# A change to a kernel

A Trainium2 kernel in raw Bass. Each change is traced through the code before it is run; then its result is given, and at the end why.

## The inputs

From the reference program:

~~~python
kernel_name = 'mk_decoder_preln_d1_seqx_r8_916a0b'
~~~

The reference program's inputs, by name, type and shape:

~~~text
x: float32 [4, 256, 256]
ctx_512: float32 [4, 256, 64]
L0_attn_W_in: float32 [4640, 256]
L0_attn_conv_w: float32 [4352, 4]
L0_attn_conv_b: float32 [4352]
L0_attn_D: float32 [32]
L0_attn_z_bias: float32 [256]
L0_attn_W_out: float32 [256, 256]
L0_xattn_W: float32 [1, 128]
L0_xattn_b: float32 [1]
L0_ffn_Wr: float32 [256, 7]
L0_ffn_br: float32 [7]
L0_ffn_gate_bias: float32 [7]
L0_ffn_Wup: float32 [7, 256, 256]
L0_ffn_bup: float32 [7, 256]
L0_ffn_Wgate: float32 [7, 256, 256]
L0_ffn_bgate: float32 [7, 256]
L0_ffn_Wdown: float32 [7, 256, 256]
L0_ffn_bdown: float32 [7, 256]
L0_ffn_Wsu: float32 [256, 256]
L0_ffn_bsu: float32 [256]
L0_ffn_Wsg: float32 [256, 256]
L0_ffn_bsg: float32 [256]
L0_ffn_Wsd: float32 [256, 256]
L0_ffn_bsd: float32 [256]
~~~

## The kernel

This version passes the check below. Parts that the changes do not touch are left out, as marked.

~~~python
from contextlib import ExitStack
import concourse.bass as bass
from concourse import mybir
P = 128
F32 = mybir.dt.float32
F32R = mybir.dt.float32r
I32 = mybir.dt.int32
BF16 = mybir.dt.bfloat16
ALU = mybir.AluOpType
ACT = mybir.ActivationFunctionType
AX = mybir.AxisListType
NSEQ, SEQ, DM = 4, 256, 256
T = NSEQ * SEQ // P
HALF = 512
KD = DM // P
NH, HD, NS = 32, 8, 64
PAIRS = NH // 2
TAPS = 4
# ... lines 19 to 22 left out
ZA = DM + NH
NE = 8
NR = 7
TOPK = 2
EPS = 1e-5
ROOT_GUESS = 0x5F3759DF - 2**31
P_SEM = 0.6
NEG = -1e30
CTX = 64
BLOCK = 16
STEP0, STEPS = 32, P // BLOCK - 1
def decoder_layer(nc, x, ctx_in, W_in, conv_w, conv_b, D, z_bias, W_out, xw, xb, Wr, br, gate_bias,
                  Wup, bup, Wgate, bgate, Wdown, bdown, Wsu, bsu, Wsg, bsg, Wsd, bsd, out):
    x_v = x.rearrange("b (c p) d -> p (b c) d", p=P)
# ... lines 37 to 43 stand in the diff
        def sem(name):
# ... lines 45 to 52 stand in the diff
        stats = sb("stats", [P, 2 * T, 6])
        mv = sb("mv", [P, 2 * T, 2])
        var = sb("var", [P, 2 * T])
        bits = sb("bits", [P, 2 * T], I32)
        rstd = sb("rstd", [P, 2 * T])
        nt0 = sb("nt0", [P, 2 * T])
        nt1 = sb("nt1", [P, 2 * T])
        shift = sb("shift", [P, T])
        uth = sb("uth", [P, KD, T * P], F32R)
        utl = sb("utl", [P, KD, T * P], F32R)
        xtok = sb("xtok", [P, T, DM])
        xsd = sb("xsd", [P, NSEQ, DM])
        xn = sb("xn", [P, T, DM])
        zT = sb("zT", [P, KD, T * P])
# ... lines 67 to 79 stand in the diff
        wth = [parts[:, i, :].rearrange("p (a k c) -> p a k c", a=2, k=KD) for i in range(2)]
        wtl = [parts[:, 2 + i, :].rearrange("p (a k c) -> p a k c", a=2, k=KD) for i in range(2)]
        conv = [sb(f"conv{i}", [P, 2, T * P]) for i in range(2)]
        taps = [sb(f"taps{i}", [P, 2, TAPS]) for i in range(2)]
        tap_b = [sb(f"tap_b{i}", [P, 2]) for i in range(2)]
        cl = [sb(f"cl{i}", [STEP0 + STEPS, 2, P], BF16) for i in range(2)]
        with ExitStack() as scan:
            cr = [scan.enter_context(nc.sbuf_tensor(f"cr{i}", [STEP0 + STEPS, 2, T, P], BF16)) for i in range(2)]
# ... lines 88 to 93 left out
        btok = sb("btok", [P, NSEQ, P])
        state = sb("state", [P, NSEQ, 2, HD])
# ... lines 96 to 103 stand in the diff
        wi_wj = sb("wi_wj", [CTX, 2])
        wj_rep = sb("wj_rep", [CTX, P])
        xbb = sb("xbb", [P, 1])
# ... lines 107 to 112 left out
        b_rows = sb("b_rows", [2 * NE, DM])
        b_cols = sb("b_cols", [P, NE, 2, KD])
        eb = [sb(f"eb{i}", [P, 2, KD]) for i in range(2)]
        bd = sb("bd", [NE, DM])
# ... lines 117 to 133 left out
        wo_raw = ew_raw[0][:, 2, :].rearrange("p (a d) -> p a d", a=2)
        ctx_raw = ew_raw[1][:, 0, :].rearrange("p (t d) -> p t d", t=T)
# ... lines 136 to 141 stand in the diff
            return zT[:, v // 2, HALF * (v % 2):HALF * (v % 2 + 1)]
        x_in = [sem(f"x_in{i}") for i in range(2)]
        w_in = [sem(f"w_in{i}") for i in range(2)]
        taps_in = [sem(f"taps_in{i}") for i in range(2)]
# ... lines 146 to 168 stand in the diff
        proj_done, acc_first, tap_done = sem("proj_done"), sem("acc_first"), sem("tap_done")
        expo_done, exp_done, cb_done = sem("expo_done"), sem("exp_done"), sem("cb_done")
# ... lines 171 to 212 left out
        def _(sp):
# ... lines 214 to 217 left out
            def load_w(m, q):
                at_least(sp, w_turned, m - 1)
                sp.dma_start(w_raw[q][:], rows(W_in, m)).then_inc(w_in[q], 16)
            def load_taps(m, q):
                at_least(sp, tap_done, 12 * (m - 1))
                sp.dma_start(taps[q][:], rows(conv_w, m)).then_inc(taps_in[q], 16)
                for j in range(2):
                    sp.dma_start(tap_b[q][:, j:j + 1], rows(conv_b.unsqueeze(1), m)[:, j, :]).then_inc(taps_in[q], 16)
            def load_cum(m, q):
                at_least(sp, expo_done, 4 * (m - 2))
                for s in range(3):
                    sp.dma_start(cl[q][T * s:T * s + T, :, :],
                                 cum_dram[s, bass.ds(2 * T * (m - 1), 2 * T), :]
                                 .rearrange("(j t) k -> t j k", j=2)).then_inc(cum_in[q], 16)
                sp.dma_start(cr[q][24:27, :, :, :].rearrange("s j t k -> s (j t k)"),
                             cum_dram[:, bass.ds(2 * T * (m - 1), 2 * T), :]
                             .rearrange("s r k -> s (r k)")).then_inc(cum_in[q], 16)
# ... lines 235 to 244 stand in the diff
                for i in range(4):
                    src = yev[q][32 * i:32 * i + 2 * HD, :].rearrange("p (h t) -> p h t", h=2)[:, h, :]
                    dst = yi[c0:c0 + 2 * HD, k, :].rearrange("p (h b c t) -> p h b c t", h=2, b=2, c=2)
                    sp.dma_start(dst[:, h, i // 2, i % 2, :], src).then_inc(landed, 16)
            for i in range(2):
                sp.dma_start(xres[:, 4 * i:4 * i + 4, :], x_v[:, 4 * i:4 * i + 4, :]).then_inc(x_in[i], 16)
            load_w(0, 0)
            sp.dma_start(wz_rawz, W_in[C_Z:C_Z + DM, :].rearrange("(a p) d -> p a d", p=P)).then_inc(wz_in, 16)
# ... lines 253 to 288 stand in the diff
                    load_cum(n + 1, 1 - q)
                if n > 1:
# ... lines 291 to 317 left out
            for i in range(4):
                sp.wait_ge(acc_done, T * (NE - 1) + 2 * i + 2)
# ... lines 320 to 322 left out
        def _(pool):
            steps = [0]
            def link(ins):
                steps[0] += 1
                ins.then_inc(const_chain, 1)
                pool.wait_ge(const_chain, steps[0])
# ... lines 329 to 338 stand in the diff
            for q in range(2):
# ... lines 340 to 366 stand in the diff
                    pool.tensor_copy(xp[q][:, :, j, HD * j:HD * (j + 1)], xtok[:, :, bass.ds(c0 + HD * j, HD)])
                pool.tensor_copy(xs[q][:], xsd[:, :, bass.ds(c0, 2 * HD)]).then_inc(xp_done, 1)
# ... lines 369 to 377 stand in the diff
            for b in range(NSEQ):
                ins = pool.tensor_tensor(by_head(xsd[:, b, :]), by_head(xtok[:, 2 * b, :]),
# ... lines 380 to 382 left out
            def decay_c(n, k, q):
                pool.wait_ge(ecx_in[q], 32 * (k + q))
                pool.wait_ge(tap_done, 12 * n + 12)
                at_least(pool, inter_done, n - 1)
                odd = conv[q][:, 1, :].rearrange("p (b c t) -> p b c t", b=NSEQ, c=2)[:, :, 1, :]
                pool.tensor_tensor(ce[:], odd, ecx[q][:], ALU.mult).then_inc(ce_done, 1)
# ... lines 389 to 421 left out
        def _(act):
            steps = [0]
            def link(ins):
                steps[0] += 1
                ins.then_inc(act_chain, 1)
                act.wait_ge(act_chain, steps[0])
# ... lines 428 to 431 left out
            def split_w(m, q):
                act.wait_ge(w_turned, m + 1)
                at_least(act, proj_done, 4 * (m - 1))
                act.copy(parts[:, q, :], bank[6][:]).then_inc(wth_done, 1)
            def first_tap(m, k, q, u):
                act.wait_ge(proj_done, 4 * m + u + 1)
                if u == 0:
                    act.wait_ge(taps_in[q], 48 * (k + 1))
                j, h = u // 2, u % 2
                act.activation(conv[q][:, j, HALF * h:HALF * (h + 1)], bank[u % 2][:], ACT.Identity,
                               bias=tap_b[q][:, j:j + 1], scale=taps[q][:, j, TAPS - 1:TAPS]).then_inc(acc_first, 1)
            def normalise(c, tiles, rounds):
                act.wait_ge(norm_done, rounds)
                for i, t in enumerate(tiles):
                    act.activation(xn[:, t, :], xres[:, t, :], ACT.Identity, bias=nt1[:, c + i:c + i + 1],
                                   scale=rstd[:, c + i:c + i + 1]).then_inc(xn2_done, 1)
# ... lines 448 to 495 stand in the diff
                         bank[2 + i][:].rearrange("p (b d) -> p b d", b=2)).then_inc(pair_read, 1)
# ... lines 497 to 506 stand in the diff
                act.activation(zgate(v), zgate(v), ACT.Copy, bias=0.5, scale=0.5).then_inc(zgate_done, 1)
            def pairwise(u):
                act.wait_ge(pair_read, 3)
                for t in ((1, 3), (5, 7), (0, 2), (4, 6))[u]:
                    if t == 0:
                        act.wait_ge(sig_done, 4)
                    act.activation(sig[:, t, :], sig[:, t - t % 2, :], ACT.Tanh, scale=0.5,
                                   bias=si[:, t:t + 1]).then_inc(sig_done, 1)
# ... lines 515 to 593 left out
            def expert(e, k, q):
# ... lines 595 to 621 left out
                for v in range(4):
                    act.wait_ge(gate2_done, 4 * e + v + 1)
                    at_least(act, el_done, 4 * (e - 1) + v + 1)
                    act.activation(e32[:, v, :], bank[v][:], ACT.Silu,
                                   bias=eb[q][:, 1, v % 2:v % 2 + 1]).then_inc(silu2_done, 1)
                    if v:
                        round_e(v - 1)
                    if first and v == 0:
                        for i in range(2):
                            act.wait_ge(prob_turned, i + 1)
                            act.copy(probT[:, HALF * i:HALF * (i + 1)], bank[4 + i][0:NE, :]).then_inc(prob_read, 1)
# ... lines 633 to 635 left out
        def _(dve):
            steps = [0]
            def link(ins):
# ... lines 639 to 651 stand in the diff
                link(dve.tensor_scalar(rstd[:, s].bitcast(I32), bits[:, s], -1, ROOT_GUESS, ALU.mult, ALU.add))
                h, e = nt0, nt1
                link(dve.scalar_tensor_tensor(out=h[:, s], in0=rstd[:, s], scalar=0.5, in1=var[:, s],
                                              op0=ALU.mult, op1=ALU.mult))
                for i in range(3):
                    link(dve.tensor_tensor(e[:, s], h[:, s], rstd[:, s], ALU.mult))
                    if i < 2:
                        dve.scalar_tensor_tensor(out=h[:, s], in0=e[:, s], scalar=1.5, in1=h[:, s],
# ... lines 660 to 667 stand in the diff
                    dve.tensor_scalar(xn[:, t, :], xres[:, t, :], mv[:, c, 0:1], rstd[:, c:c + 1],
                                      ALU.subtract, ALU.mult).then_inc(xn_done, 1)
            def rest_turned(i, b):
                h, k = i % 4 // 2, i % 2
                s = slice(HALF * h, HALF * (h + 1))
                dve.wait_ge(uth_done, i + 1)
                dve.tensor_tensor(utl[:, k, s], bank[b][:], f32(uth[:, k, s]), ALU.subtract).then_inc(utl_done, 1)
            def rest_w(m, q):
                dve.wait_ge(wth_done, m + 1)
                dve.tensor_tensor(parts[:, 2 + q, :], bank[6][:],
                                  f32(parts[:, q, :]), ALU.subtract).then_inc(wtl_done, 1)
            def other_taps(m, q, u, ds=range(1, TAPS)):
                j, h = u // 2, u % 2
                src = bank[u % 2][:].rearrange("p (b l) -> p b l", b=2)
                dst = conv[q][:, j, HALF * h:HALF * (h + 1)].rearrange("p (b l) -> p b l", b=2)
                if ds[0] == 1:
                    dve.wait_ge(acc_first, 4 * m + u + 1)
                for d in ds:
                    if d > 1:
                        dve.wait_ge(tap_done, 3 * (4 * m + u) + d - 1)
                    dve.scalar_tensor_tensor(
                        out=dst[:, :, d:SEQ], in0=src[:, :, 0:SEQ - d], scalar=taps[q][:, j, TAPS - 1 - d:TAPS - d],
                        in1=dst[:, :, d:SEQ], op0=ALU.mult, op1=ALU.add).then_inc(tap_done, 1)
# ... lines 691 to 736 stand in the diff
                    dve.wait_ge(z_gated, 4)
                for q in range(2):
# ... lines 739 to 741 left out
                c = slice(HALF * half, HALF * (half + 1))
                dve.tensor_tensor(yi[:, k, c], yi[:, k, c], yD[:, k, c], ALU.add).then_inc(y_sum, 1)
# ... lines 744 to 750 stand in the diff
                dve.tensor_tensor(wrl[:, :, 0:NR], wr_raw[:, :, 0:NR], f32(wrh[:, :, 0:NR]),
                                  ALU.subtract).then_inc(wr_done, 1)
            def rest_weights(e, q, j):
                dve.wait_ge(ewh_done, 3 * e + j + 1)
                dve.tensor_tensor(ewl[q][:, j, :, :].rearrange("p k d -> p (k d)"), ew_raw[q][:, j, :],
                                  f32(ewh[q][:, j, :, :].rearrange("p k d -> p (k d)")), ALU.subtract).then_inc(ewl_done, 1)
# ... lines 757 to 763 stand in the diff
                            other_taps(n + 1, 1 - q, 1)
# ... lines 765 to 767 left out
                    dve.scalar_tensor_tensor(out=g[b][:], in0=dec[b][:], scalar=1.0, in1=bank[2 + b][:],
                                             op0=ALU.min, op1=ALU.mult).then_inc(g_done, 1)
# ... lines 770 to 814 left out
            rest_turned(7, 7)
# ... lines 816 to 822 stand in the diff
                me = bg[:].unsqueeze(3).to_broadcast([P, T, NR, NR])
# ... lines 824 to 879 left out
        def _(pe):
            def three(dst, passes, n):
                for k in range(n):
                    for i, (left, right) in enumerate(passes(k)):
                        ins = pe.matmul(dst, left, right, start=(k == 0 and i == 0), stop=(k == n - 1 and i == 2))
                return ins
            def turn_w(m, k, q, waits):
                pe.wait_ge(w_in[q], 16 * (k + 1))
                waits()
                for j in range(2):
                    for d in range(KD):
                        c = (2 * j + d) * P
                        ins = pe.transpose(bank[6][:, c:c + P], w_raw[q][:, j, d * P:(d + 1) * P], ident[:])
                ins.then_inc(w_turned, 1)
# ... lines 894 to 906 left out
            def project(m, q, u):
                for i in range(3 * KD):
                    project_pass(m, q, u, i)
# ... lines 910 to 919 left out
            def keep_warm(b, operand, count):
                for _ in range(count):
                    pe.matmul(bank[b][:, 0:operand.shape[1]], operand[:, 0:P], operand, start=True, stop=True)
# ... lines 923 to 925 left out
            for k in range(KD):
                for j in range(2):
                    pe.transpose(bank[4 + k][:, j * P:(j + 1) * P], wz_rawz[:, j, k * P:(k + 1) * P], ident[:])
                pe.transpose(bank[4 + k][:, DM:ZA], wz_rawa[:, k * P:(k + 1) * P], ident[0:NH, 0:NH]).then_inc(wz_turned, 1)
# ... lines 930 to 932 left out
            turn_w(1, 0, 1, lambda: pe.wait_ge(wtl_done, 1))
            def project_z(v):
                c, h = slice(P * (v // 2), P * (v // 2 + 1)), slice(HALF * (v % 2), HALF * (v % 2 + 1))
                three(bank[2 + v][:], lambda k: [(wzh[:, k, c], uth[:, k, h]), (wzh[:, k, c], utl[:, k, h]),
                                                 (wzl[:, k, c], uth[:, k, h])], KD).then_inc(z_done, 1)
# ... lines 938 to 977 stand in the diff
                        col = (2 * t + c) * P
# ... lines 979 to 1000 stand in the diff
            pe.wait_ge(wj_done, 1)
            for i in range(2):
                pe.matmul(bank[2 + i][:], wj_rep[:], ctxT[:, HALF * i:HALF * (i + 1)], start=True, stop=True).then_inc(pair_done, 1)
# ... lines 1004 to 1015 stand in the diff
                if u == 0:
                    pe.wait_ge(xp_done, n)
                    at_least(pe, y_read, n - 1)
                first = u == 0 or (isinstance(n, int) and n == PAIRS and u == 2)
# ... lines 1020 to 1185 left out
            def logits(i):
# ... lines 1187 to 1189 left out
                three(bank[4 + i][0:NE, :], lambda k: [(wrh[:, k, :], uth[:, k, s]), (wrh[:, k, :], utl[:, k, s]),
                                                       (wrl[:, k, :], uth[:, k, s])], KD).then_inc(lg_done, 1)
# ... lines 1192 to 1196 left out
            def turn_prob():
                pe.wait_ge(prob_done, 1)
                for i in range(2):
                    for t in range(4):
                        ins = pe.transpose(bank[4 + i][0:NE, t * P:(t + 1) * P], prob[:, 4 * i + t, :], ident[:])
# ... lines 1202 to 1207 stand in the diff
                        ins = pe.matmul(bank[4 + i][:, DM * t:DM * (t + 1)], probT[:, tt * P:(tt + 1) * P], bd[:],
                                        start=True, stop=True)
# ... lines 1210 to 1253 left out
~~~

## The check

Each version is built for the chip and then run in the instruction-level simulator with its race detector on. The run must end, and the outputs must be finite and agree with the reference within bounds. A version can fail by a data race, a semaphore race, a deadlock, NaN or inf, wrong values, a read of memory that it has not written, or a refusal by the build. The simulator fills memory that was never written with NaN and refuses most reads of bytes that still belong to an earlier tile.

## Change 1, to the kernel above

~~~diff
--- before.py
+++ after.py
@@ -37,7 +37,7 @@
     out_v = out.rearrange("b (c p) d -> p (b c) d", p=P)
     ctx_v = ctx_in.rearrange("b (c p) d -> p (b c) d", p=P)
     cum_dram = nc.dram_tensor("cum_dram", (3, NH * T, P), BF16, kind="Internal").ap()
-    ecum_dram = nc.dram_tensor("ecum_dram", (NH * T, P), F32, kind="Internal").ap()
+    ecum_dram = nc.dram_tensor("ecum_dram", (NH * NSEQ, P), F32, kind="Internal").ap()
     with ExitStack() as stack:
         def sb(name, shape, dt=F32):
             return stack.enter_context(nc.sbuf_tensor(name, shape, dt))
@@ -45,8 +45,8 @@
             return stack.enter_context(nc.semaphore(name))
         bank = [stack.enter_context(nc.psum_tensor(f"bank{i}", [P, HALF], F32)) for i in range(8)]
         ident = sb("ident", [P, P])
-        neg_tri = sb("neg_tri", [P, P])
-        neg_ones = sb("neg_ones", [P, P])
+        tab = sb("tab", [STEP0 + STEPS, P])
+        carry = sb("carry", [P, 2 * P])
         causal = sb("causal", [P, P])
         earlier = sb("earlier", [P, NR, NR])
         xres = sb("xres", [P, T, DM])
@@ -67,13 +67,13 @@
         yD = sb("yD", [P, KD, T * P])
         yi = sb("yi", [P, KD, T * P])
         sig = sb("sig", [P, T, DM])
-        a_log = sb("a_log", [P, T, NH])
-        neg_abs = sb("neg_abs", [P, T, NH])
-        dts = sb("dts", [P, NH, T])
-        cum = sb("cum", [P, NH, T])
-        cumT = sb("cumT", [P, 2, P])
-        cpartsT = sb("cpartsT", [P, 3, 2, P], BF16)
-        ecumT = sb("ecumT", [P, 2, P])
+        soft = sb("soft", [P, 2 * P])
+        dts = sb("dts", [P, 2 * P])
+        cum = sb("cum", [P, 2 * P])
+        crest = sb("crest", [P, 2 * P])
+        cparts = sb("cparts", [P, 3, 2 * P], BF16)
+        ecum = sb("ecum", [P, P])
+        sdecT = sb("sdecT", [P, P])
         sdec = sb("sdec", [P, NSEQ, NH])
         w_raw = [sb(f"w_raw{i}", [P, 2, DM]) for i in range(2)]
         parts = sb("parts", [P, 8, HALF], F32R)
@@ -96,8 +96,9 @@
         ecx = [sb(f"ecx{i}", [P, NSEQ, P]) for i in range(2)]
         ce = sb("ce", [P, NSEQ, P])
         yev = [sb(f"yev{i}", [P, 2 * P]) for i in range(2)]
-        wzh = sb("wzh", [P, KD, ZA], F32R)
-        wzl = sb("wzl", [P, KD, ZA], F32R)
+        wzh = sb("wzh", [P, KD, DM], F32R)
+        wzl = sb("wzl", [P, KD, DM], F32R)
+        wa = sb("wa", [P, KD, NH])
         zbc = sb("zbc", [P, KD])
         dcol = sb("dcol", [P, KD])
         woT = sb("woT", [P, KD, DM])
@@ -136,6 +137,10 @@
         ctxT = ew_raw[1][0:CTX, 1:3, :].rearrange("p a n -> p (a n)")
         def f32(ap):
             return ap.bitcast(F32)
+        def rows_wide():
+            return tab[0:STEP0, 0:T].unsqueeze(1).unsqueeze(3).to_broadcast([STEP0, 2, T, P])
+        def steps_wide():
+            return tab[STEP0:STEP0 + STEPS, :].unsqueeze(1).unsqueeze(1).to_broadcast([STEPS, 2, T, P])
         def zgate(v):
             return ew_raw[1][:, v, :] if v < 3 else w_raw[1][:].rearrange("p a d -> p (a d)")
         def z_part(v):
@@ -146,23 +151,24 @@
         cum_in = [sem(f"cum_in{i}") for i in range(2)]
         ew_in = [sem(f"ew_in{i}") for i in range(2)]
         wz_in, wo_in, ctx_sm_in = sem("wz_in"), sem("wo_in"), sem("ctx_sm_in")
-        small_in = sem("small_in")
+        small_in, zb_in, brow_in = sem("small_in"), sem("zb_in"), sem("brow_in")
         cum_out, y_out = sem("cum_out"), sem("y_out")
         ecum_out, d_in = sem("ecum_out"), sem("d_in")
         ecx_in = [sem(f"ecx_in{i}") for i in range(2)]
         yev_out = [sem(f"yev_out{i}") for i in range(2)]
         y16_out = [sem(f"y16_out{i}") for i in range(2)]
         const_chain, const_done = sem("const_chain"), sem("const_done")
+        cr1_done, cr0_done = sem("cr1_done"), sem("cr0_done")
         dve_chain, act_chain = sem("dve_chain"), sem("act_chain")
+        mv_done, root_done = sem("mv_done"), sem("root_done")
         norm_done, xn_done, xn2_done = sem("norm_done"), sem("xn_done"), sem("xn2_done")
         ut_turned, uth_done, utl_done = sem("ut_turned"), sem("uth_done"), sem("utl_done")
         w_turned, wth_done, wtl_done = sem("w_turned"), sem("wth_done"), sem("wtl_done")
         wz_turned, wzh_done, wzl_done = sem("wz_turned"), sem("wzh_done"), sem("wzl_done")
-        z_done, z_read, a_done, a_read = sem("z_done"), sem("z_read"), sem("a_done"), sem("a_read")
-        nabs_done, sp_done, dt_done = sem("nabs_done"), sem("sp_done"), sem("dt_done")
-        cum_done, cum_read, cexp_done = sem("cum_done"), sem("cum_read"), sem("cexp_done")
-        cumT_done, cpart_done = sem("cumT_done"), sem("cpart_done")
-        x_turned, x_read, y_init, ecumT_done = sem("x_turned"), sem("x_read"), sem("y_init"), sem("ecumT_done")
+        z_done, z_read, a_done = sem("z_done"), sem("z_read"), sem("a_done")
+        sp_done, dt_done, cum_done, cpart_done = sem("sp_done"), sem("dt_done"), sem("cum_done"), sem("cpart_done")
+        sdecT_done, sdec_turned, cexp_done = sem("sdecT_done"), sem("sdec_turned"), sem("cexp_done")
+        x_turned, x_read, y_init, ecum_done = sem("x_turned"), sem("x_read"), sem("y_init"), sem("ecum_done")
         misc_turned, misc_read, wj_done = sem("misc_turned"), sem("misc_read"), sem("wj_done")
         ctx_turned, ctx_read = sem("ctx_turned"), sem("ctx_read")
         pair_done, pair_read = sem("pair_done"), sem("pair_read")
@@ -235,10 +241,9 @@
             def load_ecx(m, q):
                 at_least(sp, ce_done, m - 2)
                 for j in range(2):
-                    row = T * (2 * (m - 1) + j)
+                    row = NSEQ * (2 * (m - 1) + j)
                     sp.dma_start(ecx[q][NS * j:NS * (j + 1), :, :],
-                                 ecum_dram[row:row + T, :].rearrange("(b c) k -> c b k", c=2)[1]
-                                 .partition_broadcast(NS)).then_inc(ecx_in[q], 16)
+                                 ecum_dram[row:row + NSEQ, :].partition_broadcast(NS)).then_inc(ecx_in[q], 16)
             def place_y(n, q, halves, landed):
                 c0, k = 2 * HD * ((n - 1) % (PAIRS // 2)), (n - 1) // (PAIRS // 2)
                 h = slice(halves[0], halves[-1] + 1)
@@ -253,36 +258,42 @@
             sp.dma_start(wz_rawa, W_in[C_A:C_A + NH, :]).then_inc(wz_in, 16)
             load_w(1, 1)
             load_taps(0, 0)
+            with nc.allow_non_contiguous_dma(reason="256 values"):
+                sp.dma_start(zbc[:], z_bias.rearrange("(k p) -> p k", p=P)).then_inc(zb_in, 16)
+            sp.dma_start(xbb[:], xb.partition_broadcast(P)).then_inc(zb_in, 16)
             load_taps(1, 1)
-            sp.dma_start(wo_raw, W_out.rearrange("(a p) d -> p a d", p=P)).then_inc(wo_in, 16)
+            load_w(2, 0)
             sp.dma_start(ctx_raw, ctx_v).then_inc(ctx_sm_in, 16)
             with nc.allow_non_contiguous_dma(reason="128 values"):
                 sp.dma_start(wi_wj[:], xw.rearrange("a (j p) -> p (a j)", j=2)).then_inc(ctx_sm_in, 16)
-            with nc.allow_non_contiguous_dma(reason="256 values"):
-                sp.dma_start(zbc[:], z_bias.rearrange("(k p) -> p k", p=P)).then_inc(small_in, 16)
-            sp.dma_start(xbb[:], xb.partition_broadcast(P)).then_inc(small_in, 16)
-            load_w(2, 0)
+            sp.dma_start(wo_raw, W_out.rearrange("(a p) d -> p a d", p=P)).then_inc(wo_in, 16)
             with nc.allow_non_contiguous_dma(reason="256 values"):
                 for d in range(HD):
                     sp.dma_start(dcol[d::HD, :], D.rearrange("(k h) -> h k", k=KD)).then_inc(d_in, 16)
             for dst, src in ((b_rows[0:NR, :], bup), (b_rows[NR:NE, :], bsu.unsqueeze(0)),
-                             (b_rows[NE:NE + NR, :], bgate), (b_rows[NE + NR:2 * NE, :], bsg.unsqueeze(0)),
-                             (bd[0:NR, :], bdown), (bd[NR:NE, :], bsd.unsqueeze(0)),
+                             (b_rows[NE:NE + NR, :], bgate), (b_rows[NE + NR:2 * NE, :], bsg.unsqueeze(0))):
+                sp.dma_start(dst, src).then_inc(brow_in, 16)
+            load_w(3, 1)
+            sp.wait_ge(cpart_done, 1)
+            for b in range(NSEQ):
+                sp.dma_start(cum_dram.rearrange("s (h b c) k -> b h s (c k)", b=NSEQ, c=2)[b],
+                             cparts[NH * b:NH * (b + 1), :, :]).then_inc(cum_out, 16)
+            sp.wait_ge(ecum_done, 1)
+            for b in range(NSEQ):
+                sp.dma_start(ecum_dram.rearrange("(h b) k -> b h k", b=NSEQ)[b],
+                             ecum[NH * b:NH * (b + 1), :]).then_inc(ecum_out, 16)
+            sp.wait_ge(const_done, 2)
+            sp.wait_ge(cr1_done, 2)
+            sp.wait_ge(cum_out, 16 * NSEQ)
+            load_cum(1, 1)
+            sp.wait_ge(ecum_out, 16 * NSEQ)
+            load_ecx(1, 1)
+            load_taps(2, 0)
+            for dst, src in ((bd[0:NR, :], bdown), (bd[NR:NE, :], bsd.unsqueeze(0)),
                              (brb[:, 0, :], br.partition_broadcast(P)), (brb[:, 1, :], gate_bias.partition_broadcast(P)),
                              (wr_raw[:, :, 0:NR], Wr.rearrange("(k p) e -> p k e", p=P))):
                 sp.dma_start(dst, src).then_inc(small_in, 16)
-            load_w(3, 1)
-            load_taps(2, 0)
-            sp.wait_ge(cpart_done, 1)
-            sp.dma_start(cum_dram.rearrange("s (c p) k -> p s c k", p=P), cpartsT[:]).then_inc(cum_out, 16)
-            sp.wait_ge(ecumT_done, 1)
-            sp.dma_start(ecum_dram.rearrange("(c p) k -> p c k", p=P), ecumT[:]).then_inc(ecum_out, 16)
-            sp.wait_ge(cum_out, 16)
-            sp.wait_ge(const_done, 2)
-            load_cum(1, 1)
-            sp.wait_ge(ecum_out, 16)
-            load_ecx(1, 1)
-            sp.wait_ge(const_done, 3)
+            sp.wait_ge(cr0_done, 2)
             for n in range(1, PAIRS + 1):
                 q = n % 2
                 if n < PAIRS:
@@ -329,10 +340,23 @@
             link(pool.memset(ident[:], 0.0))
             pool.affine_select(out=ident[:], in_=ident[:], compare_op=ALU.not_equal, fill=1.0,
                                base=0, pattern=[[-1, P]], channel_multiplier=1).then_inc(const_done, 1)
-            link(pool.memset(neg_ones[:], -1.0))
-            link(pool.affine_select(out=neg_tri[:], in_=neg_ones[:], compare_op=ALU.is_ge, fill=0.0,
-                                    base=0, pattern=[[1, P]], channel_multiplier=-1))
-            link(pool.memset(earlier[:], 1.0))
+            rows, steps_of = tab[0:STEP0, 0:T], tab[STEP0:STEP0 + STEPS, :]
+            link(pool.memset(rows, 0.0))
+            link(pool.memset(steps_of, NEG))
+            for s in range(3):
+                link(pool.affine_select(out=rows, in_=rows, compare_op=ALU.not_equal, fill=-1.0, base=-T * s,
+                                        pattern=[[-1, T]], channel_multiplier=1))
+            link(pool.affine_select(out=steps_of, in_=steps_of, compare_op=ALU.is_ge, fill=0.0, base=0,
+                                    pattern=[[1, P]], channel_multiplier=-BLOCK))
+            link(pool.affine_select(out=steps_of, in_=steps_of, compare_op=ALU.is_ge, fill=0.0, base=BLOCK - 1,
+                                    pattern=[[-1, P]], channel_multiplier=BLOCK))
+            pool.memset(earlier[:], 1.0).then_inc(const_done, 1)
+            for q in (1, 0):
+                link(pool.memset(cl[q][:], 1.0))
+                link(pool.affine_select(out=cl[q][STEP0:STEP0 + STEPS, :, :], in_=cl[q][STEP0:STEP0 + STEPS, :, :],
+                                        compare_op=ALU.is_ge, fill=0.0, base=-BLOCK,
+                                        pattern=[[0, 2], [1, P]], channel_multiplier=-BLOCK))
+            pool.wait_ge(xn_done, 4)
             link(pool.affine_select(out=earlier[:], in_=earlier[:], compare_op=ALU.is_gt, fill=0.0,
                                     base=0, pattern=[[1, NR], [-1, NR]], channel_multiplier=0))
             link(pool.memset(state[:], 0.0))
@@ -340,27 +364,12 @@
                 link(pool.memset(xp[q][:], 0.0))
             link(pool.memset(prob[:], 1.0))
             link(pool.memset(causal[:], 1.0))
-            link(pool.affine_select(out=causal[:], in_=causal[:], compare_op=ALU.is_ge, fill=0.0,
-                                    base=0, pattern=[[1, P]], channel_multiplier=-1))
-            for q in (1, 0):
-                link(pool.memset(cl[q][:], 1.0))
-                link(pool.memset(cr[q][0:STEP0, :, :, :], 0.0))
-                link(pool.memset(cr[q][STEP0:STEP0 + STEPS, :, :, :], NEG))
-                link(pool.affine_select(out=cl[q][STEP0:STEP0 + STEPS, :, :], in_=cl[q][STEP0:STEP0 + STEPS, :, :],
-                                        compare_op=ALU.is_ge, fill=0.0, base=-BLOCK,
-                                        pattern=[[0, 2], [1, P]], channel_multiplier=-BLOCK))
-                step = cr[q][STEP0:STEP0 + STEPS, :, :, :]
-                link(pool.affine_select(out=step, in_=step, compare_op=ALU.is_ge, fill=0.0, base=0,
-                                        pattern=[[0, 2], [0, T], [1, P]], channel_multiplier=-BLOCK))
-                link(pool.affine_select(out=step, in_=step, compare_op=ALU.is_ge, fill=0.0, base=BLOCK - 1,
-                                        pattern=[[0, 2], [0, T], [-1, P]], channel_multiplier=BLOCK))
-                rows = cr[q][0:STEP0, :, :, :]
-                for s in range(3):
-                    last_one = pool.affine_select(out=rows, in_=rows, compare_op=ALU.not_equal, fill=-1.0, base=-T * s,
-                                                  pattern=[[0, 2], [-1, T], [0, P]], channel_multiplier=1)
-                    if s < 2:
-                        link(last_one)
-                last_one.then_inc(const_done, 1)
+            pool.affine_select(out=causal[:], in_=causal[:], compare_op=ALU.is_ge, fill=0.0,
+                               base=0, pattern=[[1, P]], channel_multiplier=-1).then_inc(const_done, 1)
+            pool.wait_ge(const_done, 3)
+            pool.tensor_copy(cr[0][0:STEP0, :, :, :], rows_wide()).then_inc(cr0_done, 1)
+            pool.tensor_copy(cr[0][STEP0:STEP0 + STEPS, :, :, :], steps_wide()).then_inc(cr0_done, 1)
+            pool.wait_ge(cr0_done, 2)
             def prepare(m, q):
                 c0 = 2 * HD * (m - 1)
                 for j in range(2):
@@ -369,9 +378,10 @@
             def by_head(ap):
                 return ap.rearrange("p (h d) -> p h d", h=NH)
             pool.wait_ge(d_in, 16 * HD)
-            pool.wait_ge(tap_done, 12)
-            for c in range(KD):
-                ins = pool.tensor_scalar(yD[:, c, :], conv[0][:, c, :], dcol[:, c:c + 1], None, ALU.mult)
+            for u in range(4):
+                c, h = u // 2, slice(HALF * (u % 2), HALF * (u % 2 + 1))
+                pool.wait_ge(tap_done, 3 * (u + 1))
+                ins = pool.tensor_scalar(yD[:, c, h], conv[0][:, c, h], dcol[:, c:c + 1], None, ALU.mult)
             ins.then_inc(y_init, 1)
             pool.wait_ge(x_read, 4)
             pool.wait_ge(cexp_done, 1)
@@ -448,48 +458,58 @@
             def evacuate_z(v):
                 act.wait_ge(z_done, v + 1)
                 act.activation(z_part(v), bank[2 + v][:], ACT.Identity, bias=zbc[:, v // 2:v // 2 + 1]).then_inc(z_read, 1)
+            def evacuate_x(i):
+                act.wait_ge(x_turned, i + 1)
+                act.copy(xtok[:, 2 * i:2 * i + 2, :].rearrange("p t d -> p (t d)"), bank[2 + i % 2][:]).then_inc(x_read, 1)
+            act.preload_act_table(ACT.Sqrt)
+            act.wait_ge(const_done, 2)
+            act.copy(cr[1][0:STEP0, :, :, :], rows_wide()).then_inc(cr1_done, 1)
+            act.copy(cr[1][STEP0:STEP0 + STEPS, :, :, :], steps_wide()).then_inc(cr1_done, 1)
             split_w(0, 0)
             for k in range(KD):
                 act.wait_ge(wz_turned, k + 1)
-                act.copy(wzh[:, k, :], bank[4 + k][:, 0:ZA]).then_inc(wzh_done, 1)
+                act.copy(wa[:, k, :], bank[4 + k][:, DM:ZA])
+                act.copy(wzh[:, k, :], bank[4 + k][:, 0:DM]).then_inc(wzh_done, 1)
+            act.wait_ge(mv_done, 1)
+            act.activation(rstd[:, 0:T], mv[:, 0:T, 1], ACT.Sqrt, bias=EPS).then_inc(root_done, 1)
             normalise(4, range(4, 8), 1)
+            act.preload_act_table_set("natural_log_exp_and_others")
             for i in range(4):
                 split_turned(i, i)
             split_w(1, 1)
             first_tap(0, 0, 0, 0)
+            act.wait_ge(a_done, 1)
+            link(act.activation(soft[:], bank[7][:, 0:2 * P], ACT.Abs))
+            link(act.activation(soft[:], soft[:], ACT.Exp, scale=-1.0))
+            act.activation(soft[:], soft[:], ACT.Ln, bias=1.0).then_inc(sp_done, 1)
             first_tap(0, 0, 0, 1)
-            act.wait_ge(a_done, 1)
-            act.copy(a_log[:].rearrange("p t h -> p (t h)"), bank[7][:, 0:T * NH]).then_inc(a_read, 1)
-            act.wait_ge(small_in, 11 * 16)
+            act.wait_ge(zb_in, 32)
             evacuate_z(0)
             evacuate_z(1)
             first_tap(0, 0, 0, 2)
             evacuate_z(2)
+            act.wait_ge(cum_done, 1)
+            act.activation(ecum[:], cum[:, P:2 * P], ACT.Exp).then_inc(ecum_done, 1)
+            act.activation(sdecT[:], cum[:, 0:P], ACT.Exp, bias=cum[:, P - 1:P], scale=-1.0).then_inc(sdecT_done, 1)
+            first_tap(0, 0, 0, 3)
             evacuate_z(3)
-            act.wait_ge(nabs_done, 1)
-            link(act.activation(neg_abs[:], neg_abs[:], ACT.Exp))
-            first_tap(0, 0, 0, 3)
-            act.activation(neg_abs[:], neg_abs[:], ACT.Ln, bias=1.0).then_inc(sp_done, 1)
+            evacuate_x(0)
+            evacuate_x(1)
+            first_tap(1, 0, 1, 0)
             for i in range(2):
                 act.wait_ge(ctx_turned, i + 1)
                 act.copy(ctxT[:, HALF * i:HALF * (i + 1)], bank[(4, 7)[i]][0:CTX, :]).then_inc(ctx_read, 1)
-            first_tap(1, 0, 1, 0)
-            act.wait_ge(cumT_done, 1)
-            act.wait_ge(cpart_done, 1)
-            act.activation(ecumT[:], bank[4][:, 0:2 * P].rearrange("p (c k) -> p c k", c=2), ACT.Exp).then_inc(ecumT_done, 1)
-            for i in range(2):
-                act.wait_ge(x_turned, i + 1)
-                act.copy(xtok[:, 2 * i:2 * i + 2, :].rearrange("p t d -> p (t d)"), bank[2 + i % 2][:]).then_inc(x_read, 1)
             act.wait_ge(misc_turned, 1)
             act.copy(b_cols[:].rearrange("p e a k -> p k a e"),
                      bank[6][:, 0:KD * 2 * NE].rearrange("p (k a e) -> p k a e", k=KD, a=2)).then_inc(misc_read, 1)
             first_tap(1, 0, 1, 1)
-            for i in range(2, 4):
-                act.wait_ge(x_turned, i + 1)
-                act.copy(xtok[:, 2 * i:2 * i + 2, :].rearrange("p t d -> p (t d)"), bank[2 + i % 2][:]).then_inc(x_read, 1)
+            evacuate_x(2)
+            evacuate_x(3)
+            act.wait_ge(sdec_turned, 1)
+            act.copy(sdec[:].rearrange("p b h -> p (b h)"), bank[7][:, 0:P]).then_inc(cexp_done, 1)
+            act.wait_ge(misc_turned, 2)
+            act.copy(woT[:].rearrange("p k d -> p (k d)"), bank[5][:]).then_inc(misc_read, 1)
             first_tap(1, 0, 1, 2)
-            act.wait_ge(cum_read, 1)
-            act.activation(sdec[:], sdec[:], ACT.Exp).then_inc(cexp_done, 1)
             for i in range(2):
                 act.wait_ge(pair_done, i + 1)
                 act.copy(sig[:].rearrange("p (b c) d -> p b c d", c=2)[:, 2 * i:2 * i + 2, 0, :],
@@ -497,10 +517,9 @@
             act.wait_ge(pair_done, 3)
             link(act.activation(si[:], bank[6][:, 0:T], ACT.Identity, bias=xbb[:, 0:1]))
             act.activation(si[:], si[:], ACT.Identity, scale=0.5).then_inc(pair_read, 1)
+            split_w(2, 0)
             first_tap(1, 0, 1, 3)
-            split_w(2, 0)
-            act.wait_ge(misc_turned, 2)
-            act.copy(woT[:].rearrange("p k d -> p (k d)"), bank[5][:]).then_inc(misc_read, 1)
+            act.preload_act_table(ACT.Exp)
             def gate_of_z(v):
                 act.activation(zgate(v), z_part(v), ACT.Tanh, scale=0.5).then_inc(ztanh_done, 1)
                 act.wait_ge(ztanh_done, v + 1)
@@ -639,13 +658,16 @@
                 steps[0] += 1
                 ins.then_inc(dve_chain, 1)
                 dve.wait_ge(dve_chain, steps[0])
-            def moments(first, tiles, tile):
+            def moments(first, tiles, tile, done=None):
                 for i, t in enumerate(tiles):
                     ins = dve.bn_stats(stats[:, first + i, :], tile(t))
                 link(ins)
                 for i in range(len(tiles)):
                     ins = dve.bn_aggr(mv[:, first + i, :], stats[:, first + i, :])
-                link(ins)
+                if done is None:
+                    link(ins)
+                else:
+                    ins.then_inc(done, 1)
             def inverse_roots(s):
                 link(dve.tensor_scalar(var[:, s], mv[:, s, 1], EPS, None, ALU.add))
                 link(dve.tensor_scalar(bits[:, s], var[:, s].bitcast(I32), 1, None, ALU.logical_shift_right))
@@ -660,8 +682,22 @@
                                                  op0=ALU.subtract, op1=ALU.mult)
                     link(dve.scalar_tensor_tensor(out=rstd[:, s], in0=e[:, s], scalar=1.5, in1=rstd[:, s],
                                                   op0=ALU.subtract, op1=ALU.mult))
+                means_by_roots(s)
+            def means_by_roots(s):
                 dve.scalar_tensor_tensor(out=nt1[:, s], in0=mv[:, s, 0], scalar=-1.0, in1=rstd[:, s],
                                          op0=ALU.mult, op1=ALU.mult).then_inc(norm_done, 1)
+            def roots_of_x(s):
+                dve.wait_ge(mv_done, 1)
+                dve.tensor_scalar(var[:, s], mv[:, s, 1], EPS, None, ALU.add)
+                dve.wait_ge(root_done, 1)
+                link(dve.reciprocal(rstd[:, s], rstd[:, s]))
+                h, e = nt0, nt1
+                link(dve.scalar_tensor_tensor(out=h[:, s], in0=rstd[:, s], scalar=-0.5, in1=var[:, s],
+                                              op0=ALU.mult, op1=ALU.mult))
+                link(dve.tensor_tensor(e[:, s], h[:, s], rstd[:, s], ALU.mult))
+                link(dve.scalar_tensor_tensor(out=rstd[:, s], in0=e[:, s], scalar=1.5, in1=rstd[:, s],
+                                              op0=ALU.add, op1=ALU.mult))
+                means_by_roots(s)
             def normalise(first, tiles):
                 for i, t in enumerate(tiles):
                     c = first + i
@@ -691,46 +727,38 @@
             def from_x(t):
                 dve.wait_ge(x_in[t // 4], 16)
                 return xres[:, t, :]
-            moments(0, range(T), from_x)
-            inverse_roots(slice(0, T))
+            dve.memset(carry[:], 1.0)
+            moments(0, range(T), from_x, mv_done)
+            roots_of_x(slice(0, T))
             normalise(0, range(4))
             rest_w(0, 0)
-            rest_turned(0, 0)
-            rest_turned(1, 1)
             for k in range(KD):
                 dve.wait_ge(wzh_done, k + 1)
-                dve.tensor_tensor(wzl[:, k, :], bank[4 + k][:, 0:ZA], f32(wzh[:, k, :]), ALU.subtract).then_inc(wzl_done, 1)
-            rest_turned(2, 2)
-            rest_turned(3, 3)
+                dve.tensor_tensor(wzl[:, k, :], bank[4 + k][:, 0:DM], f32(wzh[:, k, :]), ALU.subtract).then_inc(wzl_done, 1)
+            for i in range(4):
+                rest_turned(i, i)
+            rest_w(1, 1)
+            dve.memset(carry[:, P:P + 1], 0.0)
             other_taps(0, 0, 0)
-            rest_w(1, 1)
             other_taps(0, 0, 1)
+            dve.wait_ge(sp_done, 1)
+            dve.scalar_tensor_tensor(out=dts[:], in0=bank[7][:, 0:2 * P], scalar=0.0, in1=soft[:],
+                                     op0=ALU.max, op1=ALU.add).then_inc(dt_done, 1)
+            dve.wait_ge(dt_done, 1)
+            dve.tensor_tensor_scan(cum[:], carry[:], dts[:], 0.0, ALU.mult, ALU.subtract).then_inc(cum_done, 1)
             other_taps(0, 0, 2)
-            dve.wait_ge(a_read, 1)
-            dve.scalar_tensor_tensor(out=neg_abs[:], in0=a_log[:], scalar=-1.0, in1=a_log[:],
-                                     op0=ALU.mult, op1=ALU.min).then_inc(nabs_done, 1)
+            dve.wait_ge(cum_done, 1)
+            link(dve.tensor_copy(cparts[:, 0, :], cum[:]))
+            link(dve.tensor_tensor(crest[:], cum[:], cparts[:, 0, :], ALU.subtract))
+            link(dve.tensor_copy(cparts[:, 1, :], crest[:]))
+            link(dve.tensor_tensor(crest[:], crest[:], cparts[:, 1, :], ALU.subtract))
+            dve.tensor_copy(cparts[:, 2, :], crest[:]).then_inc(cpart_done, 1)
             other_taps(0, 0, 3)
-            dve.wait_ge(sp_done, 1)
-            dve.scalar_tensor_tensor(out=dts[:].rearrange("p h t -> p t h"), in0=a_log[:], scalar=0.0, in1=neg_abs[:],
-                                     op0=ALU.max, op1=ALU.add).then_inc(dt_done, 1)
             dve.wait_ge(ctx_sm_in, 32)
             dve.tensor_copy(wj_rep[:], wi_wj[:, 1:2].to_broadcast([CTX, P])).then_inc(wj_done, 1)
             other_taps(1, 1, 0)
-            dve.wait_ge(cumT_done, 1)
-            c_ps = bank[4][:, 0:2 * P].rearrange("p (c k) -> p c k", c=2)
-            link(dve.tensor_copy(cpartsT[:, 0, :, :], c_ps))
-            link(dve.tensor_tensor(cumT[:], c_ps, cpartsT[:, 0, :, :], ALU.subtract))
-            link(dve.tensor_copy(cpartsT[:, 1, :, :], cumT[:]))
-            link(dve.tensor_tensor(cumT[:], cumT[:], cpartsT[:, 1, :, :], ALU.subtract))
-            dve.tensor_copy(cpartsT[:, 2, :, :], cumT[:]).then_inc(cpart_done, 1)
             other_taps(1, 1, 1)
-            dve.wait_ge(cum_done, 1)
-            link(dve.tensor_copy(cum[:], bank[7][:, 0:T * NH].rearrange("p (h t) -> p h t", t=T)))
-            tot = bank[7][:, T * NH:2 * T * NH].rearrange("p (h b c) -> p b c h", c=2, h=NH)
-            dve.tensor_tensor(sdec[:], tot[:, :, 0, :], cum[:].rearrange("p h (b c) -> p b c h", c=2)[:, :, 0, :],
-                              ALU.subtract).then_inc(cum_read, 1)
             other_taps(1, 1, 2)
-            other_taps(1, 1, 3)
             rest_w(2, 0)
             def gate_y(k, half):
                 if half == 0:
@@ -744,7 +772,7 @@
                 dve.wait_ge(y_sum, 2 * k + half + 1)
                 dve.tensor_tensor(yi[:, k, c], yi[:, k, c], zT[:, k, c], ALU.mult).then_inc(yz_done, 1)
             def split_router():
-                dve.wait_ge(small_in, 11 * 16)
+                dve.wait_ge(small_in, 5 * 16)
                 dve.memset(f32(wrh[:]), 0.0)
                 link(dve.memset(f32(wrl[:]), 0.0))
                 link(dve.tensor_copy(wrh[:, :, 0:NR], wr_raw[:, :, 0:NR]))
@@ -757,7 +785,7 @@
             def body(n, k, q):
                 for u in range(4):
                     a, b = 4 * (n - 1) + u, u % 2
-                    if u % 2 == 0 and not (isinstance(n, int) and n == 1 and u == 0):
+                    if u % 2 == 0:
                         if u == 0:
                             other_taps(n, q, 3)
                         elif not last(n, 1):
@@ -816,7 +844,7 @@
             rest_weights(0, 0, 2)
             def route():
                 dve.wait_ge(gate_done, 1)
-                dve.wait_ge(const_done, 2)
+                dve.wait_ge(const_done, 3)
                 link(dve.tensor_tensor(lg[:], bank[6][:, 0:T * 8].rearrange("p (t e) -> p t e", t=T)[:, :, 0:NR],
                                        brb[:, 0:1, :].to_broadcast([P, T, NR]), ALU.add))
                 link(dve.tensor_tensor(bg[:], lg[:], brb[:, 1:2, :].to_broadcast([P, T, NR]), ALU.add))
@@ -938,40 +966,15 @@
             def project_a():
                 pe.wait_ge(wzl_done, KD)
                 pe.wait_ge(utl_done, 4)
-                for t in range(T):
-                    s = slice(t * P, (t + 1) * P)
-                    ins = three(bank[7][:, t * NH:(t + 1) * NH],
-                                lambda k: [(uth[:, k, s], wzh[:, k, DM:ZA]), (uth[:, k, s], wzl[:, k, DM:ZA]),
-                                           (utl[:, k, s], wzh[:, k, DM:ZA])], KD)
+                for k in range(KD):
+                    for i, u in enumerate((uth, utl)):
+                        for b in range(NSEQ):
+                            ins = pe.matmul(bank[7][NH * b:NH * (b + 1), 0:2 * P], wa[:, k, :],
+                                            f32(u[:, k, 2 * P * b:2 * P * (b + 1)]),
+                                            start=(k == 0 and i == 0), stop=(k == KD - 1 and i == 1))
                 ins.then_inc(a_done, 1)
-            project(0, 0, 0)
-            project(0, 0, 1)
-            project_a()
-            project_z(0)
-            project_z(1)
-            project(0, 0, 2)
-            project_z(2)
-            project_z(3)
-            project(0, 0, 3)
-            project(1, 1, 0)
-            pe.wait_ge(small_in, 11 * 16)
-            for k in range(KD):
-                ins = pe.transpose(bank[6][:, k * 2 * NE:(k + 1) * 2 * NE], b_rows[:, k * P:(k + 1) * P], ident[0:2 * NE, 0:2 * NE])
-            ins.then_inc(misc_turned, 1)
-            pe.wait_ge(wo_in, 16)
-            pe.wait_ge(z_read, 4)
-            pe.wait_ge(a_read, 1)
-            for k in range(KD):
-                for j in range(2):
-                    c = (2 * k + j) * P
-                    ins = pe.transpose(bank[5][:, c:c + P], wo_raw[:, j, k * P:(k + 1) * P], ident[:])
-            ins.then_inc(misc_turned, 1)
-            pe.wait_ge(ctx_sm_in, 32)
-            for i in range(2):
-                for t in range(4):
-                    ins = pe.transpose(bank[(4, 7)[i]][0:CTX, t * P:(t + 1) * P], ctx_raw[:, 4 * i + t, :], ident[:])
-                ins.then_inc(ctx_turned, 1)
             def turn_x(i):
+                pe.wait_ge(tap_done, 9 + 3 * (i // 2))
                 at_least(pe, x_read, i - 1)
                 for t in range(2):
                     for c in range(2):
@@ -979,22 +982,44 @@
                         ins = pe.transpose(bank[2 + i % 2][:, col:col + P],
                                            conv[0][:, c, (2 * i + t) * P:(2 * i + t + 1) * P], ident[:])
                 ins.then_inc(x_turned, 1)
-            pe.wait_ge(tap_done, 12)
+            project(0, 0, 0)
+            project_a()
+            project(0, 0, 1)
+            project_z(0)
+            project_z(1)
+            project(0, 0, 2)
+            project_z(2)
+            project(0, 0, 3)
+            project_z(3)
+            pe.wait_ge(z_read, 2)
             turn_x(0)
             turn_x(1)
+            project(1, 1, 0)
+            pe.wait_ge(ctx_sm_in, 32)
+            pe.wait_ge(z_read, 3)
             pe.wait_ge(dt_done, 1)
-            pe.wait_ge(const_done, 2)
-            pe.wait_ge(ctx_read, 2)
-            for c in range(2):
-                ins = pe.matmul(bank[4][:, c * P:(c + 1) * P], dts[:, 16 * c:16 * c + 16, :].rearrange("p h t -> p (h t)"),
-                                neg_tri[:], start=True, stop=True)
-            ins.then_inc(cumT_done, 1)
+            for i in range(2):
+                for t in range(4):
+                    ins = pe.transpose(bank[(4, 7)[i]][0:CTX, t * P:(t + 1) * P], ctx_raw[:, 4 * i + t, :], ident[:])
+                ins.then_inc(ctx_turned, 1)
+            pe.wait_ge(brow_in, 4 * 16)
+            pe.wait_ge(wtl_done, 2)
+            for k in range(KD):
+                ins = pe.transpose(bank[6][:, k * 2 * NE:(k + 1) * 2 * NE], b_rows[:, k * P:(k + 1) * P], ident[0:2 * NE, 0:2 * NE])
+            ins.then_inc(misc_turned, 1)
             project(1, 1, 1)
             turn_x(2)
             turn_x(3)
-            pe.matmul(bank[7][:, 0:T * NH], neg_tri[:], dts[:].rearrange("p h t -> p (h t)"), start=True, stop=True)
-            pe.matmul(bank[7][:, T * NH:2 * T * NH], neg_ones[:], dts[:].rearrange("p h t -> p (h t)"),
-                      start=True, stop=True).then_inc(cum_done, 1)
+            pe.wait_ge(sdecT_done, 1)
+            pe.wait_ge(ctx_read, 2)
+            pe.transpose(bank[7][:, 0:P], sdecT[:], ident[:]).then_inc(sdec_turned, 1)
+            pe.wait_ge(wo_in, 16)
+            pe.wait_ge(z_read, 4)
+            for k in range(KD):
+                for j in range(2):
+                    c = (2 * k + j) * P
+                    ins = pe.transpose(bank[5][:, c:c + P], wo_raw[:, j, k * P:(k + 1) * P], ident[:])
+            ins.then_inc(misc_turned, 1)
             project(1, 1, 2)
             pe.wait_ge(x_read, 4)
             pe.wait_ge(misc_read, 1)
@@ -1004,12 +1029,10 @@
             for t in range(T):
                 ins = pe.matmul(bank[6][:, t:t + 1], ctxT[:, t * P:(t + 1) * P], wi_wj[:, 0:1], start=True, stop=True)
             ins.then_inc(pair_done, 1)
+            turn_w(2, 1, 0, lambda: pe.wait_ge(pair_read, 3))
             project(1, 1, 3)
-            turn_w(2, 1, 0, lambda: pe.wait_ge(pair_read, 3))
-            keep_warm(3, uth[:, 0, 0:HALF], 8)
-            pe.wait_ge(cpart_done, 1)
             pe.wait_ge(misc_read, 2)
-            pe.wait_ge(cum_read, 1)
+            pe.wait_ge(cexp_done, 1)
             def weigh(n, q, u):
                 a, h, j = 4 * (n - 1) + u, u // 2, u % 2
                 pe.wait_ge(masked, a + 1)
@@ -1202,6 +1225,7 @@
                     ins.then_inc(prob_turned, 1)
             def down_biases():
                 pe.wait_ge(prob_read, 2)
+                pe.wait_ge(small_in, 5 * 16)
                 for i in range(4):
                     for t in range(2):
                         tt = 2 * i + t
~~~

### Trace

1. The hunks in order.
- `ecum_dram` shrinks to `(NH * NSEQ, P)`.
- `neg_tri` and `neg_ones` become `tab` [39,128] and `carry`.
- The decay buffers become `soft`, `dts`, `cum`, `crest`, `cparts`, `ecum`, `sdecT`. `wzh` and `wzl` lose NH columns and `wa` is added.
- `rows_wide` and `steps_wide` are broadcast views of `tab`. New semaphores are `zb_in`, `brow_in`, `cr1_done`, `cr0_done`, `mv_done`, `root_done`, `sdecT_done`, `sdec_turned`, `ecum_done`.
- `load_ecx` row indexing changes; the SP prologue is reordered.
- Pool builds `tab`, then `cl`, then `cr[0]`. ACT builds `cr[1]`. `yD` is made in four pieces.
- The ACT prologue is reordered and gains a Sqrt and an Abs/Exp/Ln chain.
- DVE gains `roots_of_x` and a scan; its tap order changes, and `body` takes the tap 3 of n=1.
- PE gets a new `project_a`, `turn_x` waits and an `sdecT` transpose; banks 2 to 7 are reused in a new order.

2. DRAM layout. `cum_dram.rearrange("s (h b c) k -> b h s (c k)")[b]` is [32,3,256] and matches `cparts[32b:32b+32]`. Row = 8h+2b+c, and `load_cum` reads rows 16(m-1) to 16(m-1)+15, which are two heads. `ecum` rows are 4h+b, and `load_ecx` takes `row = NSEQ * (2 * (m - 1) + j)`, four rows. Four DMAs each give 64, the value in `16 * NSEQ`. The layout closes.

3. Input counts. `zb_in` gets zbc and xbb: 32. `brow_in` gets four DMAs: 64. `small_in` gets two for `bd`, two for `brb` and one for `wr_raw`: 80 = 5*16. The old 11 is 2+4+5. `down_biases` adds `pe.wait_ge(small_in, 5 * 16)` before it reads `bd`. These close.

4. `project_a`. Is the accumulation over quadrants sound? Each b writes partitions 32b to 32b+31, columns 0 to 255 of bank 7, with four matmuls: (k,i) = (0,0) starts and (1,1) stops. Starts in different quadrants of one bank are independent, as the Trainium skill's PSUM page says. `wa` is written just before the ACT copy that increments `wzh_done`; DVE waits for that, and PE waits `wzl_done, KD`. Operands are both fp32 views. It closes.

5. Scan. `carry` is all 1.0, then column 128 is 0.0, with linked DVE instructions between the memsets. cum[i] = carry[i]*state - dts[i], so column 128 restarts the chunk. `dve.wait_ge(dt_done, 1)` precedes the read. Softplus is max(a,0)+ln(1+exp(-|a|)), with each ACT step linked. `sdecT` = exp(cum[127]-cum), transposed to columns b*32+h, which fits `sdec`'s `p (b h)`. The values agree.

6. `roots_of_x`. rstd becomes 1/sqrt(var+EPS), h = -0.5*r*var, e = h*r, r = (e+1.5)*r: one Newton step with correct signs. The operands are ordered by `mv_done`, `root_done` and links. Whether a float bias of EPS is accepted by the builder is not settled by the printed lines; the ScalarE page allows an immediate bias.

7. PSUM reuse. z0 to z3 use banks 2 to 5. `turn_x` takes banks 2 and 3 after `z_read, 2`; ctx takes bank 4 after `z_read, 3` and bank 7 after `dt_done` (DVE's read, itself after ACT's `sp_done`). The bias turn takes bank 6 after `wtl_done, 2`; `wo` takes bank 5 after `z_read, 4`; `sdecT` takes bank 7 after `ctx_read, 2`. The pair matmuls take banks 2 and 3 after `x_read, 4`. All close. `turn_x(0)` reads columns 0 to 255 of both c, needing u=0 and u=2, so `tap_done` 9; `turn_x(2)` needs u=3, 12. The formula gives these.

8. Does the order hang? ACT reaches softplus after one tap; PE gives project 0, then `a_done`. DVE waits for `acc_first` 2, which follows softplus on ACT and needs only project 1. ACT then needs z0, z1, project 2 (bank 0, taps of u=0), z2, `cum_done`, project 3, z3, x0, x1. PE issues these with prerequisites already met. For tap 3 of m=1, `split_w(2,0)` and `rest_w(2, 0)` precede it and PE turns w2 before `project(1, 1, 3)`. No cycle appears.

9. Constants: who prepares `cl[1]` and `cr[1]` before `load_cum(1, 1)`? That call DMAs into `cl[1]` partitions 0 to 23 and `cr[1][24:27]`. SP waits `const_done, 2`, `cr1_done, 2` and `cum_out, 64`.
`cr[1]`: ACT waits `const_done, 2`, by which time `tab` is linked, and both copies increment `cr1_done`. That side is ordered.
`cl[1]`: the second `const_done` increment is `pool.memset(earlier[:], 1.0).then_inc(const_done, 1)`. Only afterwards does Pool run `for q in (1, 0): link(pool.memset(cl[q][:], 1.0))` and its `affine_select`. So `const_done` = 2 says nothing of the memset of `cl[1]`. In the version before, the second increment sat on `last_one` of q=1, after that memset.

10. Does another path order it? `cr1_done` comes from ACT, whose only shown Pool wait there is `const_done, 2`. `cum_out` follows `cpart_done`, then `cum_done`, `dt_done`, `sp_done`, `a_done`, then PE on `wzl_done` and `utl_done`, then DVE and ACT norm work on x. None of these waits for a Pool increment later than the second `const_done`. Pool's `pool.wait_ge(xn_done, 4)` runs the other way: Pool waits for DVE. `const_chain` is waited on by Pool itself in the printed lines. The first later Pool increments are the third `const_done` and `cr0_done`, and SP's `sp.wait_ge(cr0_done, 2)` stands after `load_cum(1, 1)`. Some PE and ACT prologue lines are left out; nothing printed closes the gap.

11. Consequence. Pool's memset covers all 39 partitions of `cl[1]`, and the DMA writes partitions 0 to 23 of the same bytes. Both are writes, unordered. In time the memset probably ends well before the long normalise and project path, so the values may come out right, but the order is not enforced. `cl[1]` partitions 32 to 38 are similarly unordered for their first reader unless Pool is awaited; for n=1 the loop starts after `cr0_done` on SP, though `cum_in[1]` was already filled without it.

12. The q=0 twin: `cl[0]` is linked before `cr0_done`, which SP awaits before the loop's `load_cum(2, 0)`. It closes. `earlier` and `prob` precede `const_done` 3, which `route` awaits. `yD` waits `tap_done` 3(u+1) per half, matching u = 2c+h.

13. Forecast. The arithmetic, counts and banks hold. The one fault found is the unordered pair on `cl[1]`: Pool's memset against the DMA of `load_cum(1, 1)`. The missing order is independent of schedule, so a detector that works by ordering should report a data race. Two doubts remain: a left-out wait, and the EPS bias at build.

Verdict before the run: it fails with a data race (chance of passing: 27 in 100).

### Result

The version failed with a data race.

~~~text
RaceCondition: Single-core race (core 0)
WRITE(cl1) without proper synchronization with prior op WRITE(cl1) which is Pool instruction #16, but this WRITE is only synchronized with Pool instructions through #15. The current op is SDMA packets on HWDGE queue of SP (qSPDynamicHW) engines 0,1,2,3,4,5,6,7 (#39 on engine 0).
Prior Instruction I-485 :  PL Memset out=[dt.bfloat16@cl1_set:[[256, 39], [1, 256]]] mode=Const constant=16256  update:S[const_chain]++1
Current Instruction I-98 :  SP DMACopy wait:S[cum_out]>=64 out=[dt.bfloat16@cl1_set:[[256, 8], [128, 2], [1, 128]]] in=[dt.bfloat16@cum_dram_set:[[128, 8], [1024, 2], [1, 128]]] queue=qSPDynamicHW mode=Copy oob_is_err=True cce_op=AluOpType.bypass single_packet=False ant_dge_precooked=True  update:S[cum_in1]+=16
~~~

## Trying a fix

Step 9 found this fault. Pool #16 is the memset of `cl1`; SP is synchronized with Pool only through #15. The DMA waiting for `cum_out` >= 64 is the first copy of `load_cum(1, 1)`. SP must also await the finished `cl[1]`.

~~~diff
--- before.py
+++ after.py
@@ -159,5 +159,5 @@
         y16_out = [sem(f"y16_out{i}") for i in range(2)]
         const_chain, const_done = sem("const_chain"), sem("const_done")
-        cr1_done, cr0_done = sem("cr1_done"), sem("cr0_done")
+        cr1_done, cr0_done, cl_done = sem("cr1_done"), sem("cr0_done"), sem("cl_done")
         dve_chain, act_chain = sem("dve_chain"), sem("act_chain")
         mv_done, root_done = sem("mv_done"), sem("root_done")
@@ -285,4 +285,5 @@
             sp.wait_ge(const_done, 2)
             sp.wait_ge(cr1_done, 2)
+            sp.wait_ge(cl_done, 1)
             sp.wait_ge(cum_out, 16 * NSEQ)
             load_cum(1, 1)
@@ -354,7 +355,8 @@
             for q in (1, 0):
                 link(pool.memset(cl[q][:], 1.0))
-                link(pool.affine_select(out=cl[q][STEP0:STEP0 + STEPS, :, :], in_=cl[q][STEP0:STEP0 + STEPS, :, :],
-                                        compare_op=ALU.is_ge, fill=0.0, base=-BLOCK,
-                                        pattern=[[0, 2], [1, P]], channel_multiplier=-BLOCK))
+                pool.affine_select(out=cl[q][STEP0:STEP0 + STEPS, :, :], in_=cl[q][STEP0:STEP0 + STEPS, :, :],
+                                   compare_op=ALU.is_ge, fill=0.0, base=-BLOCK,
+                                   pattern=[[0, 2], [1, P]], channel_multiplier=-BLOCK).then_inc(cl_done, 1)
+                pool.wait_ge(cl_done, 2 - q)
             pool.wait_ge(xn_done, 4)
             link(pool.affine_select(out=earlier[:], in_=earlier[:], compare_op=ALU.is_gt, fill=0.0,
~~~

The q=1 select follows its linked memset, so `cl_done` >= 1 puts both before `load_cum(1, 1)` and, through `cum_in`, before the reader. The q=0 increment comes after Pool has awaited the first, so SP's count is safe. No cycle arises, since Pool reaches these lines before `xn_done`. The risks are one more semaphore and a fault later in the reordered prologue or loop, which the stopped run never reached. Chance of passing: 72 in 100.

The patched version passed the check.

The run confirms that the order added by `cl_done` clears the reported race and that no second fault shows in the check; the patched version was not run on a chip. The patch cures the fault. SP awaits only the q=1 memset and select, so Pool's work on `cl[0]` and `causal` may still overlap `load_cum(1, 1)`. ACT keeps its early start on `cr[1]`.

## Why change 1 failed

The deciding rule, from the code and the message, is that a semaphore value covers only the instructions that carry the counted increments and the work ordered before them. Before the change the second `const_done` increment was on `last_one` of q=1, after the linked memset of `cl[1]`. The change put it on the memset of `earlier`, before the memset of `cl[1]`, and left the wait of SP at `const_done, 2`.

The Trainium skill's page "Trainium Architecture — The Big Picture" says that engines synchronize only through semaphores, so a chip does not enforce this order either. Whether the memset would ever land late there was not run.

The trace in hindsight. Step 9 decided it, by placing the second `const_done` increment before the `cl[1]` memset; step 10 ruled out the printed alternatives. Step 10 rested partly on left-out PE and ACT lines; the message settles that no such line orders the pair.

Step 11 left the first reader of partitions 32 to 38 conditional, since its waits are left out. In the patched version a reader that waits for `cum_in[1]` is ordered, because SP awaits `cl_done` 1 first, and that increment is on the select of those partitions. The EPS bias doubt is settled for the build and the simulator: the patched version keeps that line and passes.

To carry over. When setup work is reordered around a counting semaphore, recheck for each wait which instruction now carries the awaited increment, and whether the earlier work on every buffer that the waiter writes or reads is ordered before that increment or by another wait.
